# A change to a kernel

A Trainium2 kernel in Tile. Each change is traced through the code before it is run; then its result is given, and at the end why.

## The inputs

The reference program's inputs, by name, type and shape:

~~~text
x: float32 [4, 32, 32, 384]
L0_conv_w_q: float32 [384, 384]
L0_conv_b_q: float32 [384]
L0_conv_w_off0: float32 [3, 3, 64, 384]
L0_conv_b_off0: float32 [384]
L0_conv_ln_g: float32 [384]
L0_conv_ln_b: float32 [384]
L0_conv_w_offp: float32 [64, 2]
L0_conv_w_k: float32 [384, 384]
L0_conv_b_k: float32 [384]
L0_conv_w_v: float32 [384, 384]
L0_conv_b_v: float32 [384]
L0_conv_w_out: float32 [384, 384]
L0_conv_b_out: float32 [384]
L0_conv_rpe: float32 [63, 63, 6]
L1_conv_Wqkv: float32 [384, 1152]
L1_conv_Wg: float32 [384, 384]
L1_conv_bg: float32 [384]
L1_conv_Wconv: float32 [3, 3, 1, 384]
L1_conv_bconv: float32 [384]
L1_conv_Wproj: float32 [384, 384]
L1_conv_sim_alpha: float32 [1]
L1_conv_sim_beta: float32 [1]
L1_conv_group_gamma: float32 [1]
L3_conv_Wv: float32 [384, 384]
L3_conv_bv: float32 [384]
L3_conv_Wa: float32 [384, 81]
L3_conv_ba: float32 [81]
~~~

## The kernel

This version passes the check below. Parts that the changes do not touch are left out, as marked.

~~~python
from contextlib import ExitStack, contextmanager
import numpy as np
import concourse.bass as bass
import concourse.tile as tile
from concourse import mybir
from concourse.masks import make_identity
F32 = mybir.dt.float32
I32 = mybir.dt.int32
AF = mybir.ActivationFunctionType
ALU = mybir.AluOpType
AX = mybir.AxisListType
PSUM = bass.MemoryType.PSUM
DRAM = bass.MemoryType.DRAM
P = 128
NB, HW, C = 4, 32, 384
N = HW * HW
KC = C // P
NJ = N // P
G, GC = 6, 64
NH1, HD1 = 12, 32
M1 = N // 4
PW = HW + 2
NWIN = HW
WIN = HW // 2 + 2
TAB = NWIN + WIN - 1
UP = 2 * TAB - 1
WROW = HW + 4
NSTRIP = HW // 2
STRIP = UP * WROW
SLOTS = N + HW + 2
ROWP = 385
C_BQ, C_BOFF, C_BK, C_BOUT, C_BG, C_BCONV, C_WCONV = range(7)
NCOL = 6 + 9
R_LNG, R_LNB, R_BV0, R_BV3 = 0, C, 2 * C, 3 * C
R_BA = 4 * C
R_WOFFP = R_BA + 81
R_SCAL = R_WOFFP + 2 * GC
NROW = R_SCAL + 3
TRUNK_STEPS, FRONT_STEPS, LEAD = 1109.0, 714.0, 0.1
def bc(ap, axis, n):
    u = ap.unsqueeze(axis)
    shape = list(u.shape)
    shape[axis] = n
    return u.broadcast_to(shape)
class Net:
    def __init__(self, ctx, tc, a):
        self.tc, self.nc, self.a = tc, tc.nc, a
        nc = self.nc
        pool = lambda name, bufs, **kw: ctx.enter_context(
            tc.tile_pool(name=name, bufs=bufs, **kw)
# ... lines 51 to 60 left out
    def nm(self, base):
        self.n += 1
        return f"{base}_{self.n}"
    def ct(self, shape, name, dt=F32):
        return self.const.tile(shape, dt, tag=name, name=name)
    def big(self):
        return self.ps2.tile([P, N], F32, tag="big", name=self.nm("big"))
    def bank(self):
        return self.ps1.tile([P, 512], F32, tag="bank", name=self.nm("bank"))
    def consts(self):
        nc, a = self.nc, self.a
        self.ident = self.ct([P, P], "ident")
        make_identity(nc, self.ident)
        self.ones = self.ct([P, P], "ones")
        nc.gpsimd.memset(self.ones, 1.0)
        self.eps = self.ct([P, 2], "eps")
        for i, v in enumerate((1e-5, 1e-3)):
            nc.gpsimd.memset(self.eps[:, i : i + 1], v)
        self.cols = self.ct([P, KC, NCOL], "cols")
        nc.sync.dma_start(self.cols, a["cols"].rearrange("(k p) v -> p k v", p=P))
        self.boff = self.ct([P, KC, 2], "boff")
        src = a["cols"].rearrange("(k g c) v -> g c k v", g=2, c=GC)
        for g in range(2):
            for h in range(2):
                nc.scalar.dma_start(
                    self.boff[GC * h : GC * (h + 1), :, g], src[g, :, :, C_BOFF]
                )
        self.rows = self.ct([P, NROW], "rows")
# ... lines 89 to 103 left out
        nc.scalar.dma_start(self.wnorm, a["wnorm"].partition_broadcast(P))
        nc.vector.tensor_scalar(self.wnorm, self.wnorm, 0.2, None, ALU.mult)
        self.ref = self.ct([P, 2, NJ], "ref")
        nc.scalar.dma_start(self.ref, a["ref"])
# ... lines 108 to 120 left out
    def col(self, i, k):
        return self.cols[:, k, i : i + 1]
    def windows(self):
        nc, a = self.nc, self.a
        v = nc.vector
        half = self.dram.tile([G, UP, UP], F32, tag="half", name="half")
        self.strips = self.dram.tile([G * NSTRIP * STRIP, 1], F32, tag="strips", name="strips")
        with self.tc.tile_pool(name="tabs", bufs=1) as tp:
            t0 = tp.tile([TAB, G, TAB], F32, tag="t0", name="t0")
            t1 = tp.tile([TAB, G, TAB], F32, tag="t1", name="t1")
# ... lines 131 to 133 left out
            v.tensor_tensor(t1[0:n], t1[0:n], t0[0:n], ALU.add)
            v.tensor_scalar(t1[0:n], t1[0:n], 0.5, None, ALU.mult)
            for i, (t, m) in enumerate(((t0, TAB), (t1, n))):
                u = tp.tile([TAB, G, UP], F32, tag=f"u{i}", name=f"u{i}")
                v.tensor_copy(u[0:m, :, 0::2], t[0:m])
                odd = u[0:m, :, 1::2]
                v.tensor_tensor(odd, t[0:m, :, 0:n], t[0:m, :, 1:TAB], ALU.add)
                v.tensor_scalar(odd, odd, 0.5, None, ALU.mult)
                nc.scalar.dma_start(half[:, i::2, :].rearrange("g r c -> r g c"), u[0:m])
        dst = self.strips.rearrange("(g s r c) o -> g s r (c o)", g=G, s=NSTRIP, c=WROW)
        for g in range(G):
            row = half[g]
            src = bass.AP(row.tensor, row.offset, [[4, NSTRIP], [UP, UP], [1, WROW]])
            nc.scalar.dma_start(dst[g], src)
    def scratch(self):
        self.pairs = []
        for i in range(2):
            t = self.dram.tile([G * SLOTS, 2 * GC], F32, tag=f"pairs{i}", name=f"pairs{i}")
            self.pairs.append(t)
        dram = lambda name, shape: self.dram.tile(shape, F32, tag=name, name=name)
        self.x0 = [dram(f"x0_{i}", [C, N]) for i in range(2)]
# ... lines 155 to 162 left out
        self.skew = [
            self.dram.tile([NJ, P * ROWP], F32, tag=f"skew{i}", name=f"skew{i}")
            for i in range(2)
        ]
    def borders(self):
        nc = self.nc
        zero = self.ct([P, GC], "zero")
        nc.gpsimd.memset(zero, 0.0)
        top, tail = HW + 1, SLOTS - N - 1
        for t in self.pairs:
            v = t.rearrange("(g s) (y c) -> s g y c", g=G, y=2)
            for first, last, y in (
                (0, top, 0), (top + N, SLOTS, 0), (0, 1, 1), (1 + N, SLOTS, 1)
            ):
                nc.scalar.dma_start(v[first:last, :, y, :], bc(zero[0 : last - first], 1, G))
    def weights(self, name, lo=0):
        t = self.wts.tile([P, KC, C], F32, tag="w", name=self.nm("w"))
        src = self.a[name][:, lo : lo + C].rearrange("(k p) d -> p k d", p=P)
        self.nc.sync.dma_start(t, src)
        return t
    def conv_weights(self, k):
        t = self.wts.tile([P, KC, C], F32, tag="w", name=self.nm("w"))
        flat = t.rearrange("p k d -> p (k d)")
        self.nc.sync.dma_start(flat, self.a["w_off"][k * P : (k + 1) * P, :])
        return flat.rearrange("p (t c) -> p t c", t=9)
    def fetch(self, b):
        pass
    def fetch_w(self, name):
        pass
    def load(self):
        pass
    def layer0(self, b):
        if b == 0:
            for _ in self.front.layer0(b):
                pass
            self.done = self.ahead = 0.0
            self.fronts = (w for i in range(1, NB) for w in self.front.layer0(i))
    def layer1(self, b):
        pass
    def layer2(self):
        pass
    def layer3(self, b, out):
        for w in self.trunk.image(b, out):
            self.done += w / TRUNK_STEPS
            while self.ahead < self.done + LEAD:
                self.ahead += next(self.fronts, FRONT_STEPS) / FRONT_STEPS
        assert self.ahead >= min(b + 1, NB - 1)
class Lane:
    def __init__(self, net, side):
        self.net, self.side = net, side
    def __getattr__(self, name):
        return getattr(self.net, name)
    def wt(self, shape, tag, bufs=1, dt=F32):
        return self.work.tile(shape, dt, tag=tag, name=self.nm(tag), bufs=bufs)
    @contextmanager
    def scope(self, name):
        outer = self.__dict__.get("work")
        with self.tc.tile_pool(name=self.nm(name), bufs=1, side=self.side) as self.work:
            yield
        self.work = outer
    def stats(self, mv, x, k):
        v = self.nc.vector
        st = self.stat.tile([P, 2, 6], F32, tag="gn_st", name=self.nm("gn_st"), bufs=2)
        for h in range(2):
            v.bn_stats(st[:, h, :], x[:, k, h * 512 : (h + 1) * 512])
        v.bn_aggr(mv[:, k, :], st.rearrange("p h s -> p (h s)"))
    def moments(self):
        self.stat = self.work
        return self.wt([P, KC, 2], "gn_mv", 2)
    def norm(self, x, out, mv=None):
        nc = self.nc
        if mv is None:
            mv = self.moments()
            for k in range(KC):
                self.stats(mv, x, k)
        gmat = self.weights("gmat")
        near = [[k for k in range(KC) if abs(k - ko) <= 1] for ko in range(KC)]
        def groups(src):
            ps = self.bank()
            for ko in range(KC):
                for ki in near[ko]:
                    nc.tensor.matmul(
                        ps[:, ko : ko + 1],
                        gmat[:, ki, ko * P : (ko + 1) * P],
                        src[:, ki, :],
                        start=ki == near[ko][0],
                        stop=ki == near[ko][-1],
                    )
            return ps[:, 0:KC]
        mean = self.wt([P, KC], "gn_mean")
        nc.vector.tensor_scalar(mean, groups(mv[:, :, 0:1]), 1.0 / 12.0, None, ALU.mult)
        d = self.wt([P, KC, 1], "gn_d")
        d2 = d.rearrange("p k o -> p (k o)")
        m0 = mv[:, :, 0:1].rearrange("p k o -> p (k o)")
        v0 = mv[:, :, 1:2].rearrange("p k o -> p (k o)")
        nc.vector.tensor_tensor(d2, m0, mean, ALU.subtract)
        nc.vector.tensor_tensor(d2, d2, d2, ALU.mult)
        nc.vector.tensor_tensor(d2, d2, v0, ALU.add)
        rstd = self.wt([P, KC], "gn_rstd")
        nc.scalar.activation(
            rstd, groups(d), AF.Sqrt, bias=self.eps[:, 0:1], scale=1.0 / 12.0
        )
        nc.vector.reciprocal(rstd, rstd)
        for k in range(KC):
            src = x[:, k, :]
            if len(out.shape) == 4:
                src = src.rearrange("p (y x) -> p y x", y=HW)
            nc.vector.tensor_scalar(
                out[:, k],
                src,
                mean[:, k : k + 1],
                rstd[:, k : k + 1],
                ALU.subtract,
                ALU.mult,
            )
    def dense_t(self, w, src, ko, lo=0):
        nc = self.nc
        ps = self.big()
        for h in range(2):
            for ki in range(KC):
                if len(src.shape) == 4:
                    mov = src[:, ki, 1 + 16 * h : 17 + 16 * h, 1 : 1 + HW]
                else:
                    mov = src[:, ki, h * 512 : (h + 1) * 512]
                nc.tensor.matmul(
                    ps[:, h * 512 : (h + 1) * 512],
# ... lines 289 to 293 left out
        return ps
    def dense_n(self, src, w, j, lo=0, n=C):
        nc = self.nc
        ps = self.bank()
        for ki in range(KC):
            nc.tensor.matmul(
                ps[:, 0:n],
                src[:, ki, j * P : (j + 1) * P],
                w[:, ki, lo : lo + n],
                start=ki == 0,
                stop=ki == KC - 1,
            )
        return ps[:, 0:n]
class Front(Lane):
    def layer0(self, b):
        nc, v = self.nc, self.nc.vector
        with self.scope("l0"):
# ... lines 311 to 329 left out
            with self.scope("l0c"):
                w = self.weights("w_out")
                for ko in range(KC):
                    rows = slice(ko * P, (ko + 1) * P)
                    x = self.wt([P, N], "res", 2)
                    nc.sync.dma_start(x, self.x0[b % 2][rows, :])
# ... lines 336 to 339 left out
    def positions(self, oall):
        nc, v = self.nc, self.nc.vector
        NC = NJ * G
# ... lines 343 to 361 left out
        def floor(out, q, top):
            v.tensor_copy(qi, q)
            v.tensor_copy(out, qi)
            v.tensor_tensor(gt, out, q, ALU.is_gt)
            v.tensor_tensor(out, out, gt, ALU.subtract)
            v.tensor_scalar(out, out, float(top), 0.0, ALU.min, ALU.max)
        q, qc, fl, al = s("ix_q"), s("ix_qc"), s("ix_fl"), s("ix_al")
        v.tensor_scalar(q, pos, 0.5, None, ALU.add)
        v.tensor_scalar(qc, q, 0.0, float(HW + 1), ALU.max, ALU.min)
        floor(fl, qc, HW)
        v.tensor_tensor(al, q, fl, ALU.subtract)
        v.tensor_scalar(al, al, 0.0, 1.0, ALU.max, ALU.min)
        one = self.wt([P, 2, NC], "ix_one")
        v.tensor_scalar(one, al, -1.0, 1.0, ALU.mult, ALU.add)
        edge = self.wt([P, 2, NC], "ix_edge")
        v.tensor_scalar(edge[:, 0, :], fl[:, 0, :], 1.0, None, ALU.is_ge)
        v.tensor_scalar(edge[:, 1, :], fl[:, 0, :], float(HW - 1), None, ALU.is_le)
        wx = self.wt([P, 2, NC], "ix_wx")
        v.tensor_tensor(wx[:, 0, :], one[:, 0, :], edge[:, 0, :], ALU.mult)
# ... lines 381 to 388 left out
        def index(out, hi, lo, mul, which):
            v.scalar_tensor_tensor(fi2, hi, float(mul), lo, ALU.mult, ALU.add)
            v.tensor_tensor(fi, fi, bc(self.gofs[:, which, :], 1, NJ), ALU.add)
            v.tensor_copy(out, fi2)
# ... lines 393 to 397 left out
        f = self.f
        v.tensor_tensor(f[:, 0], u, fl, ALU.subtract)
        v.tensor_scalar(f[:, 1], f[:, 0], -1.0, 1.0, ALU.mult, ALU.add)
        v.tensor_scalar(q, fl, 0.25, None, ALU.mult)
        floor(qc, q, NSTRIP - 1)
        v.scalar_tensor_tensor(
            fl[:, 0, :], qc[:, 0, :], float(STRIP - 4), fl[:, 0, :], ALU.mult, ALU.add
        )
        index(self.widx[:, 0], fl[:, 1, :], fl[:, 0, :], WROW, 1)
        v.tensor_scalar(fi2, fi2, float(HW // 2 * WROW), None, ALU.add)
        v.tensor_copy(self.widx[:, 1], fi2)
        return w4, sidx
    def inputs0(self, b):
        nc, v = self.nc, self.nc.vector
        pairs = self.pairs[b % 2]
        xin = self.wt([P, NJ, C], "a12", 2)
        src = self.a["x"][b].rearrange("(j p) c -> p j c", p=P)
        for j in range(0, NJ, 2):
            nc.sync.dma_start(xin[:, j : j + 2, :], src[:, j : j + 2, :])
        x = self.wt([P, KC, N], "a12", 2)
        for j in range(NJ):
            ps = self.bank()
            for k in range(KC):
                nc.tensor.transpose(
                    ps[:, k * P : (k + 1) * P], xin[:, j, k * P : (k + 1) * P], self.ident
                )
            nc.scalar.copy(
# ... lines 425 to 434 left out
        for j in range(NJ):
            ps = self.bank()
            for k in range(KC):
                nc.tensor.transpose(
                    ps[:, k * P : (k + 1) * P], xh[:, k, j * P : (j + 1) * P], self.ident
                )
            xn = self.wt([P, C], "xn", 2)
# ... lines 442 to 450 left out
        for ko in range(KC):
            ps = self.dense_t(w, xh, ko)
            nc.scalar.activation(
                qpad[:, ko, 1 : 1 + HW, 1 : 1 + HW],
                ps.rearrange("p (y x) -> p y x", y=HW),
                AF.Identity,
                bias=self.col(C_BQ, ko),
            )
            yield 5
        oT = self.wt([P, KC, 2, N // 2], "a12", 2)
        for k in range(KC):
            ps = self.big().rearrange("p (g n) -> p g n", g=2)
            woff = self.conv_weights(k)
            for t in range(9):
                dy, dx = divmod(t, 3)
                for h in range(2):
                    for g in range(2):
                        ch = slice(GC * g, GC * (g + 1))
                        nc.tensor.matmul(
                            ps[GC * h : GC * (h + 1), g, :],
# ... lines 471 to 475 left out
            for g in range(2):
                nc.scalar.activation(
                    oT[:, k, g, :], ps[:, g, :], AF.Identity, bias=self.boff[:, k, g : g + 1]
                )
            yield 15
        oall = self.wt([P, NJ, C], "a12", 2)
        mv = self.wt([P, NJ, 2], "ln_mv")
        for j in range(NJ // 2):
            ps = self.big()
            for k in range(KC):
                for g in range(2):
                    at = (2 * k + g) * P
                    nc.tensor.transpose(
                        ps[:, at : at + P], oT[:, k, g, j * P : (j + 1) * P], self.ident
                    )
            for h in range(2):
# ... lines 492 to 500 left out
        nc.scalar.activation(
            rstd,
            mv[:, :, 1:2].rearrange("p j o -> p (j o)"),
            AF.Sqrt,
            bias=self.eps[:, 1:2],
        )
        v.reciprocal(rstd, rstd)
        for j in range(NJ):
            v.tensor_scalar(
# ... lines 510 to 512 left out
                rstd[:, j : j + 1],
                ALU.subtract,
                ALU.mult,
            )
# ... lines 517 to 529 left out
        def gather(j):
            gat = self.wt([P, G, 2, 2 * GC], "gat", 3)
            for g in range(G):
                nc.gpsimd.indirect_dma_start(
                    out=gat[:, g].rearrange("p l c -> p (l c)"),
                    out_offset=None,
                    in_=pairs[:, :],
                    in_offset=bass.IndirectOffsetOnAxis(
                        ap=sidx[:, j * G + g : j * G + g + 1], axis=0
                    ),
                )
            return gat
# ... lines 542 to 554 left out
        def turn(j, xs):
            ps = self.bank()
            for k in range(KC):
                t = nc.tensor.transpose(
                    ps[:, k * P : (k + 1) * P], xs[:, k * P : (k + 1) * P], self.ident
                )
                if k == 0:
                    pin(t)
            nc.scalar.copy(
                xsT[:, :, j * P : (j + 1) * P],
                ps[:, 0:C].rearrange("p (k n) -> p k n", k=KC),
            )
# ... lines 567 to 580 left out
        for ko in range(KC):
# ... lines 582 to 590 left out
    def load_keys(self, h):
        rows = slice((h % 2) * GC, (h % 2 + 1) * GC)
        self.nc.sync.dma_start(self.kz[h % 2][rows, :], self.k0[h * GC : (h + 1) * GC, :])
    def head0(self, h, q):
        nc, v = self.nc, self.nc.vector
        f, kz, va = self.f, self.kz[h % 2], self.va
        k, r0 = h // 2, (h % 2) * GC
        rows = slice(r0, r0 + GC)
        other = slice(GC - r0, 2 * GC - r0)
        HH, HN = HW // 2, N // 2
        both = self.qpad[:, k, 1 + HH * q : 1 + HH * (q + 1), 1 : 1 + HW]
# ... lines 602 to 604 left out
        for j in range(NJ):
            c = j * G + h
            win = self.wt([P, (HH + 1) * WROW], "win", 4)
            nc.gpsimd.indirect_dma_start(
                out=win,
                out_offset=None,
                in_=self.strips[:, :],
                in_offset=bass.IndirectOffsetOnAxis(
# ... lines 613 to 617 left out
            z = self.wt([P, HH, HW + 1], "z", 3)
            nc.scalar.activation(z, wv[:, 0:HH, 0 : HW + 1], AF.Copy, scale=sc(1, 1))
            v.scalar_tensor_tensor(
                z, wv[:, 1 : HH + 1, 0 : HW + 1], sc(0, 1), z, ALU.mult, ALU.add
            )
            lg = self.wt([P, HH, HW], "lg", 13)
            nc.scalar.activation(lg, z[:, :, 0:HW], AF.Copy, scale=sc(1, 0))
            v.scalar_tensor_tensor(lg, z[:, :, 1 : HW + 1], sc(0, 0), lg, ALU.mult, ALU.add)
            lf = lg.rearrange("p y x -> p (y x)")
            ps = self.bank()
            nc.tensor.matmul(ps, kz[:, j * P : (j + 1) * P], both, start=True, stop=True)
            v.tensor_tensor(lf, ps, lf, ALU.add)
            logits.append(lf)
            if j == 1:
                v.tensor_tensor(rmax, logits[0], lf, ALU.max)
# ... lines 633 to 635 left out
        NI = HN // P
        ps = self.bank()
        for i in range(NI):
            nc.tensor.transpose(
                ps[:, i * P : (i + 1) * P], rmax[:, i * P : (i + 1) * P], self.ident
            )
        top = self.wt([P, NI], "top", 2)
        v.tensor_reduce(top, ps.rearrange("p (i n) -> p i n", i=NI), AX.X, ALU.max)
        diag = self.wt([P, NI, P], "diag", 1)
        nc.gpsimd.tensor_tensor(diag, bc(self.ident, 1, NI), bc(top, 2, P), ALU.mult)
        ps = self.bank()
        nc.tensor.matmul(
            ps, self.ones, diag.rearrange("p i n -> p (i n)"), start=True, stop=True
        )
        tb = self.wt([P, HN], "tb", 2)
# ... lines 651 to 653 left out
        for j in range(NJ):
            lf = logits[j]
            v.tensor_tensor(lf, lf, tb, ALU.subtract)
            nc.scalar.activation(lf, lf, AF.Exp)
            for out, w in ((rows, va[:, j, h * GC : (h + 1) * GC]), (other, self.ones[:, 0:GC])):
                nc.tensor.matmul(po[out, :], w, lf, start=j == 0, stop=j == NJ - 1)
            if j % 2:
# ... lines 661 to 667 left out
    def over_sums(self, k):
        nc, v = self.nc, self.nc.vector
        t = self.wt([P, 2, NJ], "dens", 2)
        for r in range(2):
            h = 2 * k + r
            nc.sync.dma_start(t[:, r, :], self.den[h].rearrange("o (p i) -> (o p) i", p=P))
        v.reciprocal(t, t)
        for r in range(2):
            h = 2 * k + r
            nc.sync.dma_start(self.rden[h].rearrange("o (p i) -> (o p) i", p=P), t[:, r, :])
        HH, HN = HW // 2, N // 2
# ... lines 679 to 688 left out
class Trunk(Lane):
    def image(self, b, out):
        with self.scope("l1y"):
            self.q4, self.k4 = self.wt([P, N], "q4"), self.wt([P, N], "k4")
            self.xg = self.wt([P, N], "xg")
            yield from self.layer1(b)
            yield from self.layers23(b, out)
    def layer1(self, b):
        with self.scope("l1"):
            self.pair_tiles()
            with self.scope("l1a"):
                yield from self.inputs1(b)
            with self.scope("l1b"):
                self.load_sums(1)
                for p in range(NH1 // 2):
                    yield from self.pair(p)
    def inputs1(self, b):
# ... lines 706 to 714 left out
        for k in range(KC):
            xp = self.wt([P, HW + 1, HW + 1], f"xp{k}")
            nc.gpsimd.memset(xp[:, 0, :], 0.0)
            nc.gpsimd.memset(xp[:, 1:, 0:1], 0.0)
            ps = self.dense_t(w, xh, k)
            nc.scalar.activation(
                xp[:, 1:, 1:],
                ps.rearrange("p (y x) -> p y x", y=HW),
                AF.Identity,
                bias=self.col(C_BG, k),
            )
            acc = raw[:, k, :].rearrange("p (y x) -> p y x", y=HW // 2)
            for t in range(9):
                dy, dx = divmod(t, 3)
                tap = xp[:, dy : dy + HW - 1 : 2, dx : dx + HW - 1 : 2]
                wc = self.col(C_WCONV + t, k)
                if t == 0:
                    v.tensor_scalar(acc, tap, wc, self.col(C_BCONV, k), ALU.mult, ALU.add)
                else:
                    v.scalar_tensor_tensor(acc, tap, wc, acc, ALU.mult, ALU.add)
            pads.append(xp)
            yield 12
        wq, wk = self.weights("Wqkv"), self.weights("Wqkv", C)
        def queries_keys(ko):
            for w, dst in ((wq, self.qd), (wk, self.kd)):
                ps = self.dense_t(w, xh, ko)
                t = self.wt([P, N], "qk", 2)
                if dst is self.qd:
                    nc.scalar.mul(t, ps, HD1**-0.5)
                else:
                    v.tensor_copy(t, ps)
                nc.sync.dma_start(dst[ko * P : (ko + 1) * P, :], t)
        def values(js):
            for j in js:
                ps = self.dense_n(xh, wv, j)
                t = self.wt([P, C], "vn", 2)
                nc.scalar.copy(t, ps)
                nc.sync.dma_start(self.vd[j * P : (j + 1) * P, :], t)
# ... lines 753 to 757 left out
        inv = self.wt([KC * 32, N + M1], "inv")
        psx, psc = self.big(), self.bank()
        for k in range(KC):
            out = slice(32 * k, 32 * k + 32)
            sq = self.wt([P, N + M1], "sq", 2)
            nc.scalar.activation(
                sq[:, 0:N].rearrange("p (y x) -> p y x", y=HW), pads[k][:, 1:, 1:], AF.Square
            )
            nc.scalar.activation(sq[:, N:], raw[:, k, :], AF.Square)
            for ps, src in ((psx[:, 0:512], 0), (psx[:, 512:N], 512), (psc[:, 0:M1], N)):
                nc.tensor.matmul(
                    ps[out, :],
                    self.hsum,
                    sq[:, src : src + ps.shape[-1]],
                    start=True,
                    stop=True,
# ... lines 774 to 779 left out
        for part in (inv[:, 0:512], inv[:, 512:]):
            v.tensor_scalar(part, part, 1e-12, None, ALU.max)
            v.reciprocal(part, part)
        self.sums_step(0, st)
        queries_keys(2)
# ... lines 785 to 790 left out
        for k in range(KC):
            rows, heads = slice(k * P, (k + 1) * P), slice(32 * k, 32 * k + 32)
            ps, pc = self.big(), self.bank()
            for out, lo in ((ps[:, 0:512], 0), (ps[:, 512:N], 512), (pc[:, 0:M1], N)):
                nc.tensor.matmul(
# ... lines 796 to 800 left out
                )
            t = self.wt([P, N + M1], "sq", 2)
            v.tensor_tensor(
                t[:, 0:N].rearrange("p (y x) -> p y x", y=HW),
# ... lines 805 to 821 left out
    def pair_tiles(self):
        nc = self.nc
        self.qks = [[self.wt([P, N], f"{t}{i}") for t in ("qa", "ka")] for i in range(2)]
        self.gc = self.wt([P, M1], "gc")
        for r in range(2):
            rest = slice(64 * r + HD1, 64 * r + 64)
            for qa, ka in self.qks:
                nc.gpsimd.memset(qa[rest, :], 0.0)
                nc.gpsimd.memset(ka[rest, :], 1.0)
            nc.gpsimd.memset(self.xg[rest, :], 0.0)
            nc.gpsimd.memset(self.gc[rest, :], 0.0)
    def load_sums(self, p):
        ch = slice(p * 64, (p + 1) * 64)
        for h in range(2):
            rows = slice(64 * h, 64 * (h + 1))
            self.nc.sync.dma_start(self.q4[rows, :], self.qd[ch, :])
            self.nc.sync.dma_start(self.k4[rows, 0:512], self.kd[ch, h * 512 : (h + 1) * 512])
    def load_pair(self, p):
        for r in range(2):
            c0, r0 = (2 * p + r) * HD1, 64 * r
            for t, src in zip(self.qks[p % 2], (self.qd, self.kd)):
                self.nc.sync.dma_start(t[r0 : r0 + HD1, :], src[c0 : c0 + HD1, :])
    def load_lse(self, p):
        for r in range(2):
            row = 64 * r + HD1
            self.nc.sync.dma_start(
                self.qks[p % 2][0][row : row + 1, :], self.lse[p][r : r + 1, :]
            )
    def load_groups(self, p):
        nc = self.nc
        for r in range(2):
            c0, r0 = (2 * p + r) * HD1, 64 * r
            nc.sync.dma_start(self.xg[r0 : r0 + HD1, :], self.xgd[c0 : c0 + HD1, :])
            nc.sync.dma_start(self.gc[r0 : r0 + HD1, :], self.gcd[c0 : c0 + HD1, :])
    def sums_state(self):
        return [self.wt([P, 2, NJ], t) for t in ("nmax", "den")]
    def sums_step(self, i, st):
        nc, v = self.nc, self.nc.vector
        nmax, den = st
        ps = [self.big() for _ in range(2)]
        for h in range(2):
            for r in range(2):
                c = 2 * h + r
                rows = slice(HD1 * c, HD1 * (c + 1))
                nc.tensor.matmul(
                    ps[r][:, h * 512 : (h + 1) * 512],
# ... lines 868 to 872 left out
        for r in range(2):
            v.tensor_reduce(nmax[:, r, i : i + 1], ps[r], AX.X, ALU.max, negate=True)
            nc.scalar.activation(
                ps[r],
                ps[r],
                AF.Exp,
                bias=nmax[:, r, i : i + 1],
                accum_out=den[:, r, i : i + 1],
            )
    def sums_finish(self, p, st):
        nc, v = self.nc, self.nc.vector
        nmax, den = st
        d = self.wt([P, 2, NJ], "dsum")
        nc.scalar.activation(d, den, AF.Ln)
        v.tensor_tensor(d, nmax, d, ALU.subtract)
        ps = self.bank()
        nc.tensor.transpose(ps[0 : 2 * NJ, 0:P], d.rearrange("p r i -> p (r i)"), self.ident)
        row = self.wt([2 * NJ, P], "lrow")
        nc.scalar.copy(row, ps[0 : 2 * NJ, 0:P])
        nc.sync.dma_start(self.lse[p].rearrange("r (i n) -> (r i) n", i=NJ), row)
    def sims(self, p):
        nc = self.nc
        sim = self.wt([P, 2, 2, N], "sim")
        for h in range(2):
            for m in range(2):
                ps = self.big().rearrange("p (r n) -> p r n", r=2)
                for r in range(2):
                    rows = slice(64 * r, 64 * r + 64)
                    nc.tensor.matmul(
                        ps[:, r, :],
# ... lines 903 to 907 left out
                nc.scalar.activation(
                    sim[:, :, m, h * 512 : (h + 1) * 512],
                    ps,
                    AF.Sigmoid,
                    bias=self.rows[:, R_SCAL + 1 : R_SCAL + 2],
                    scale=self.rows[:, R_SCAL : R_SCAL + 1],
                )
        return sim
    def pair(self, p):
        nc, v = self.nc, self.nc.vector
        st = self.sums_state() if p + 1 < NH1 // 2 else None
        qa, ka = self.qks[p % 2]
        sim = self.sims(p)
        if p == 5:
            for k, t in enumerate((self.q4, self.k4, self.xg[0:64, :])):
                nc.sync.dma_start(t, self.yd[k * P : k * P + t.shape[0], :])
        vn = self.wt([P, NJ, 2 * HD1], "vp", 2)
# ... lines 925 to 934 left out
        def values(j, es, tot):
            rt = self.wt([P, 2], "rt", 2)
            v.scalar_tensor_tensor(rt, tot[:, :, 0], 1e-8, tot[:, :, 1], ALU.add, ALU.add)
            v.reciprocal(rt, rt)
            vs = self.wt([P, 2, HD1], "vs", 2)
            v.tensor_tensor(
                vs, vn[:, j].rearrange("p (r c) -> p r c", r=2), bc(rt, 2, HD1), ALU.mult
            )
            for h in range(2):
                for r in range(2):
                    r0 = HD1 * (2 * h + r)
                    nc.tensor.matmul(
                        av[r0 : r0 + HD1, :],
                        vs[:, r, :],
                        es[h][:, r, :],
                        start=j == 0,
                        stop=j == NJ - 1,
                    )
        for j in range(NJ):
            sg = self.wt([P, 2, 2, P], "sg", 2)
            nc.gpsimd.tensor_scalar(
                sg.rearrange("p r m n -> p (r m) n"),
                sim[:, :, :, j * P : (j + 1) * P].rearrange("p r m n -> p (r m) n"),
                self.gam[:, 0:1],
                1.0,
                ALU.mult,
                ALU.mult,
            )
            tot = self.wt([P, 2, 2], "tot", 2)
            es = []
            for h in range(2):
                cols = slice(h * 512, (h + 1) * 512)
                ps = self.big().rearrange("p (r n) -> p r n", r=2)
                for r in range(2):
                    rows = slice(64 * r, 64 * r + 64)
                    nc.tensor.matmul(
                        ps[:, r, :],
                        ka[rows, j * P : (j + 1) * P],
                        qa[rows, cols],
                        start=True,
                        stop=True,
                    )
                e = self.wt([P, 2, 512], "e", 4)
                nc.scalar.activation(e, ps, AF.Exp)
                es.append(e)
            for h in range(2):
                e = es[h]
                i0, i1 = 4 * h, 4 * h + 4
                mid = min(max(j, i0), i1)
                first = max(j + 1, i0)
                if first < i1:
                    n = i1 - first
                    tag = f"gn{n}" if h == j // 4 else f"gf{j}"
                    keep = self.wt([P, 2, n * P], tag)
                    for i in range(first, i1):
                        kept[j, i] = keep[:, :, (i - first) * P : (i - first + 1) * P]
                for r in range(2):
                    ps = self.bank()
                    for i in range(i0, mid):
                        nc.tensor.transpose(
                            ps[:, (i - i0) * P : (i - i0 + 1) * P], kept[i, j][:, r, :], self.ident
                        )
                    if mid < i1:
                        for m in range(2):
                            nc.tensor.matmul(
                                ps[:, (mid - i0) * P :],
                                sg[:, r, m, :],
                                sim[:, r, m, mid * P : i1 * P],
                                start=m == 0,
                                stop=m == 1,
                            )
                    if first < i1:
                        nc.scalar.copy(keep[:, r, :], ps[:, (first - i0) * P :])
                    v.scalar_tensor_tensor(
                        e[:, r, :], ps, self.gam[:, 1:2], e[:, r, :], ALU.add, ALU.mult,
                        accum_out=tot[:, r, h : h + 1],
                    )
                if h == 0 and st:
                    for i in (0, 1) if j == 0 else (j + 1,):
                        if i < NJ:
                            self.sums_step(i, st)
            if late:
                values(*late.pop())
            late.append((j, es, tot))
            if st and j == NJ - 1:
                self.sums_finish(p + 1, st)
                self.load_lse(p + 1)
                if p + 2 < NH1 // 2:
                    self.load_sums(p + 2)
            yield 14
        values(*late.pop())
        y = self.wt([P, 512], "y")
        nc.scalar.copy(y, av)
        out = self.yd[p * 64 : (p + 1) * 64, :] if p < 5 else self.xg[64:P, :]
        for h in range(2):
            nc.sync.dma_start(out[:, h * 512 : (h + 1) * 512], y[64 * h : 64 * h + 64, :])
    def layers23(self, b, out):
        with self.scope("l23"):
            self.x = self.wt([P, KC, N], "x")
            yield from self.out1(b)
            yield from self.layer2()
            yield from self.layer3(b, out)
    def out1(self, b):
        nc, v = self.nc, self.nc.vector
        for k in range(KC):
            nc.scalar.dma_start(self.x[:, k, :], self.x1[b % 2][k * P : (k + 1) * P, :])
        w = self.weights("Wproj")
        y = (self.q4, self.k4, self.xg)
        self.mv = [self.moments() for _ in range(2)]
        ps = {}
        def part(ko, ks):
            if ko not in ps:
                ps[ko] = self.big()
            for h in range(2):
                for ki in ks:
                    nc.tensor.matmul(
                        ps[ko][:, h * 512 : (h + 1) * 512],
                        w[:, ki, ko * P : (ko + 1) * P],
                        y[ki][:, h * 512 : (h + 1) * 512],
                        start=ki == 0,
                        stop=ki == KC - 1,
                    )
        part(0, (0, 1))
        part(1, (0, 1))
        for ko in range(KC):
            part(ko, (2,) if ko < 2 else (0, 1, 2))
            v.tensor_tensor(self.x[:, ko, :], ps[ko], self.x[:, ko, :], ALU.add)
            self.stats(self.mv[0], self.x, ko)
            yield 6
    def layer2(self):
        nc, v = self.nc, self.nc.vector
        with self.scope("l2"):
            xp = self.wt([P, KC, HW, HW + 4], "xp")
            for lo in (0, HW + 2):
                nc.gpsimd.memset(xp[:, :, :, lo : lo + 2], 0.0)
            self.norm(self.x, xp[:, :, :, 2 : 2 + HW], self.mv[0])
            yield 15
            band = self.weights("band")
            num, den = [], []
            for k in range(KC):
                sq = self.wt([P, HW, HW + 4], "sq", 2)
                nc.scalar.activation(sq, xp[:, k], AF.Square)
                t = self.wt([P, HW, HW + 2], "t")
                d = self.wt([P, HW, HW], "d", KC)
                v.tensor_tensor(t, sq[:, :, 0 : HW + 2], sq[:, :, 1 : HW + 3], ALU.add)
                v.tensor_tensor(d, t[:, :, 0:HW], t[:, :, 2 : HW + 2], ALU.add)
                v.tensor_tensor(d, d, sq[:, :, 4 : HW + 4], ALU.add)
                for lo in (0, HW - 2):
                    e = d[:, :, lo : lo + 2]
                    v.tensor_tensor(e, e, bc(self.wnorm[:, lo : lo + 2], 1, HW), ALU.mult)
                den.append(d.rearrange("p y x -> p (y x)"))
                ps = self.big()
                for h in range(2):
                    for i in range(5):
                        nc.tensor.matmul(
                            ps[:, h * 512 : (h + 1) * 512],
                            self.ident,
                            xp[:, k, 16 * h : 16 * h + 16, i : i + HW],
                            start=i == 0,
                            stop=i == 4,
                        )
                s = self.wt([P, N], "s", KC)
                nc.scalar.activation(s, ps, AF.Square)
                num.append(s)
                yield 12
            def box20(src, ko):
                ps = self.big()
                near = [k for k in range(KC) if abs(k - ko) <= 1]
                for q in range(2):
                    for k in near:
                        nc.tensor.matmul(
                            ps[:, q * 512 : (q + 1) * 512],
                            band[:, k, ko * P : (ko + 1) * P],
                            src[k][:, q * 512 : (q + 1) * 512],
                            start=k == near[0],
                            stop=k == near[-1],
                        )
                return ps
            dns = []
            for ko in range(KC):
                ps = box20(den, ko)
                none = self.wt([P, N], "none", 2)
                v.tensor_scalar(none, ps, 0.0, None, ALU.is_equal)
                dn = self.wt([P, N], "dn", KC)
                v.scalar_tensor_tensor(dn, ps, 5.0, none, ALU.mult, ALU.add)
                x = self.x[:, ko, :]
                nc.gpsimd.tensor_tensor(x, none, x, ALU.add)
                dns.append(dn)
            for ko in range(KC):
                psn, dn, x = box20(num, ko), dns[ko], self.x[:, ko, :]
                v.reciprocal(dn, dn)
                v.tensor_tensor(dn, psn, dn, ALU.mult)
                v.tensor_tensor(x, dn, x, ALU.add)
                self.stats(self.mv[1], self.x, ko)
                yield 14
    def layer3(self, b, out):
        nc, v = self.nc, self.nc.vector
        skew = self.skew[b % 2]
        with self.scope("l3"):
            xh = self.wt([P, KC, N], "xh")
            urow = self.wt([P, NJ, ROWP], "urow")
            nc.gpsimd.memset(urow, 0.0)
            apad = self.wt([81, PW, PW], "apad")
            nc.gpsimd.memset(apad, 0.0)
            w = self.weights("Wv")
            self.norm(self.x, xh, self.mv[1])
            yield 15
            attn = self.wt([P, NJ, 81], "attn")
            for j in range(NJ):
                ps = self.dense_n(xh, self.wa, j, n=81)
                v.tensor_tensor(attn[:, j, :], ps, self.rows[:, R_BA : R_BA + 81], ALU.add)
            av = attn.rearrange("p j (a q) -> p (j a) q", q=9)
            red = self.wt([P, NJ * 9], "red")
            v.tensor_reduce(red, av, AX.X, ALU.max)
            v.tensor_tensor(av, av, bc(red, 2, 9), ALU.subtract)
            af = attn.rearrange("p j a -> p (j a)")
            nc.scalar.activation(af, af, AF.Exp)
            v.tensor_reduce(red, av, AX.X, ALU.add)
            v.reciprocal(red, red)
            v.tensor_tensor(av, av, bc(red, 2, 9), ALU.mult)
            vals = self.wt([P, NJ, C], "vals")
            def values(js):
                for j in js:
                    ps = self.dense_n(xh, w, j)
                    v.tensor_tensor(
                        vals[:, j, :], ps, self.rows[:, R_BV3 : R_BV3 + C], ALU.add
                    )
            values(range(NJ // 2))
            ps = self.big()
            for j in range(NJ):
                nc.tensor.transpose(
                    ps[0:81, j * P : (j + 1) * P], attn[:, j, :], self.ident
                )
            nc.scalar.copy(
                apad[:, 1 : 1 + HW, 1 : 1 + HW],
                ps[0:81, :].rearrange("p (y x) -> p y x", y=HW),
            )
            yield 30
            ps = self.bank()
            nc.vector.memset(ps, 0.0)
            for i in range(5):
                for h in range(2):
                    for odd in range(2):
                        q = 2 * i + odd
                        if q > 8:
                            continue
                        oy, ox = q // 3 - 1, q % 3 - 1
                        y0, x0 = 1 - oy + 16 * h, 1 - ox
                        r0 = 64 * h + 32 * odd
                        nc.tensor.matmul(
                            ps[r0 : r0 + 25, :],
                            self.sel[:, q, :],
                            apad[:, y0 : y0 + 16, x0 : x0 + HW],
                            start=i == 0,
                            stop=q > 6,
                        )
            ut = self.wt([P, N // 2], "ut")
            nc.scalar.copy(ut, ps)
            ps = self.bank()
            for j in range(NJ // 2):
                nc.tensor.transpose(
                    ps[:, j * P : (j + 1) * P], ut[:, j * P : (j + 1) * P], self.ident
                )
            uv = ps.rearrange("p (j h o u) -> p h j o u", h=2, o=2, u=32)
            us = self.wt([P, 2, NJ // 2, 25], "us")
            for h in range(2):
                nc.scalar.copy(us[:, h], uv[:, h, :, 0, 0:25])
                v.tensor_tensor(us[:, h], us[:, h], uv[:, h, :, 1, 0:25], ALU.add)
            us = us.rearrange("p h j u -> p (h j) u")
            yield 20
            mt = self.wt([P, NJ, C], "mt")
            xm = self.xmask.rearrange("p (y x) -> p y x", y=5)
            lo = P - 2 * HW - 2
            for j in range(NJ):
                eng = nc.sync if j % 2 == 0 else nc.scalar
                v.tensor_tensor(
                    urow[:, j, lo : lo + 5 * HW].rearrange("p (y x) -> p y x", y=5)[:, :, 0:5],
                    us[:, j, :].rearrange("p (y x) -> p y x", y=5),
                    xm,
                    ALU.mult,
                )
                eng.dma_start(skew[j].rearrange("(p c) -> p c", p=P), urow[:, j, :])
                row = skew[j]
                eng.dma_start(
                    mt[:, j, :], bass.AP(row.tensor, row.offset, [[C, P], [1, C]])
                )
            values(range(NJ // 2, NJ))
            ys = []
            for i in range(NJ):
                pt = self.big()
                for k in range(KC):
                    nc.tensor.transpose(
                        pt[:, k * P : (k + 1) * P], self.x[:, k, i * P : (i + 1) * P], self.ident
                    )
                y = self.wt([P, C], "y", NJ)
                nc.scalar.copy(y, pt[:, 0:C])
                ys.append(y)
            yield 20
            for i in range(NJ):
                ps = self.bank()
                near = [j for j in range(NJ) if abs(i - j) <= 1]
                for j in near:
                    c0 = P * (i - j) + P
                    nc.tensor.matmul(
                        ps[:, 0:C],
                        mt[:, j, c0 : c0 + P],
                        vals[:, j, :],
                        start=j == near[0],
                        stop=j == near[-1],
                    )
                y = ys[i]
                v.tensor_tensor(y, ps[:, 0:C], y, ALU.add)
                nc.sync.dma_start(out[i * P : (i + 1) * P, :], y)
                yield 4
def layouts(i):
    f32 = lambda t: np.ascontiguousarray(t, dtype=np.float32)
    d = {"x": f32(i["x"].reshape(NB, N, C))}
    for name in ("w_q", "w_k", "w_v", "w_out"):
        d[name] = f32(i["L0_conv_" + name])
    for name in ("Wqkv", "Wg", "Wproj"):
        d[name] = f32(i["L1_conv_" + name])
    for name in ("Wv", "Wa"):
        d[name] = f32(i["L3_conv_" + name])
    vec = [i["L0_conv_" + n] for n in ("b_q", "b_off0", "b_k", "b_out")]
    vec += [i["L1_conv_" + n] for n in ("bg", "bconv")]
    d["cols"] = f32(
        np.concatenate([np.stack(vec, 1), i["L1_conv_Wconv"].reshape(9, C).T], 1)
    )
    d["rows"] = f32(
        np.concatenate(
# ... lines 1265 to 1278 left out
    c = np.arange(C)
    d["gmat"] = f32(c[:, None] // 12 == c[None, :] // 12)
    d["band"] = f32((c[:, None] >= c[None, :] - 10) & (c[:, None] <= c[None, :] + 9))
    p = np.arange(P)
    d["blk"] = f32(p[:, None] // HD1 == p[None, :] // HD1)
    x = np.arange(HW)
    d["wnorm"] = f32([np.sum(np.abs(x - k) <= 2) for k in range(HW)])
# ... lines 1286 to 1288 left out
    e = np.arange(-2, 3)
    ok = ((p % HW)[:, None] + e >= 0) & ((p % HW)[:, None] + e < HW)
    d["xmask"] = f32(np.broadcast_to(ok[:, None, :], (P, 5, 5)).reshape(P, 25))
    sel = np.zeros((9, 9, 9, 25), np.float32)
    for a in range(9):
# ... lines 1294 to 1298 left out
def kernel(**inputs):
# ... lines 1300 to 1303 left out
    a = {
        k: nc.dram_tensor(f"in_{k}", v.shape, F32, kind="ExternalInput").ap()
        for k, v in arrays.items()
    }
    out = nc.dram_tensor("out_0", (NB, N, C), F32, kind="ExternalOutput").ap()
# ... lines 1309 to 1323 left out
~~~

## The check

Each version is built for the chip and then run in the instruction-level simulator with its race detector on. The run must end, and the outputs must be finite and agree with the reference within bounds. A version can fail by a data race, a semaphore race, a deadlock, NaN or inf, wrong values, a read of memory that it has not written, or a refusal by the build. The simulator fills memory that was never written with NaN and refuses most reads of bytes that still belong to an earlier tile. Tile gives a tile its slot at its first write; tiles of one tag take their slots in the order in which the code first writes them, while other ready work may be reordered; a deadlock over slots is found when the kernel is built.

## Change 1, to the kernel above

~~~diff
--- before.py
+++ after.py
@@ -1071,10 +1071,28 @@
             yield 15
             band = self.weights("band")
             num, den = [], []
-            for k in range(KC):
-                sq = self.wt([P, HW, HW + 4], "sq", 2)
+            def squares(k):
+                sq = self.wt([P, HW, HW + 4], "sq", 3)
                 nc.scalar.activation(sq, xp[:, k], AF.Square)
-                t = self.wt([P, HW, HW + 2], "t")
+                two = self.wt([P, HW, HW + 2], "t", 2)
+                v.tensor_tensor(two, xp[:, k, :, 0 : HW + 2], xp[:, k, :, 1 : HW + 3], ALU.add)
+                ps = self.big()
+                for h in range(2):
+                    rows = slice(16 * h, 16 * h + 16)
+                    for i, src in enumerate(
+                        (two[:, rows, 0:HW], two[:, rows, 2 : 2 + HW], xp[:, k, rows, 4 : 4 + HW])
+                    ):
+                        nc.tensor.matmul(
+                            ps[:, h * 512 : (h + 1) * 512],
+                            self.ident,
+                            src,
+                            start=i == 0,
+                            stop=i == 2,
+                        )
+                s = self.wt([P, N], "s", KC)
+                nc.scalar.activation(s, ps, AF.Square)
+                num.append(s)
+                t = self.wt([P, HW, HW + 2], "t", 2)
                 d = self.wt([P, HW, HW], "d", KC)
                 v.tensor_tensor(t, sq[:, :, 0 : HW + 2], sq[:, :, 1 : HW + 3], ALU.add)
                 v.tensor_tensor(d, t[:, :, 0:HW], t[:, :, 2 : HW + 2], ALU.add)
@@ -1083,20 +1101,6 @@
                     e = d[:, :, lo : lo + 2]
                     v.tensor_tensor(e, e, bc(self.wnorm[:, lo : lo + 2], 1, HW), ALU.mult)
                 den.append(d.rearrange("p y x -> p (y x)"))
-                ps = self.big()
-                for h in range(2):
-                    for i in range(5):
-                        nc.tensor.matmul(
-                            ps[:, h * 512 : (h + 1) * 512],
-                            self.ident,
-                            xp[:, k, 16 * h : 16 * h + 16, i : i + HW],
-                            start=i == 0,
-                            stop=i == 4,
-                        )
-                s = self.wt([P, N], "s", KC)
-                nc.scalar.activation(s, ps, AF.Square)
-                num.append(s)
-                yield 12
             def box20(src, ko):
                 ps = self.big()
                 near = [k for k in range(KC) if abs(k - ko) <= 1]
@@ -1111,22 +1115,38 @@
                         )
                 return ps
             dns = []
-            for ko in range(KC):
+            def denominator(ko):
                 ps = box20(den, ko)
-                none = self.wt([P, N], "none", 2)
-                v.tensor_scalar(none, ps, 0.0, None, ALU.is_equal)
-                dn = self.wt([P, N], "dn", KC)
+                none = self.wt([P, HW * (HW + 4)], "sq", 3)[:, 0:N]
+                nc.scalar.activation(none, ps, AF.Sign)
+                nc.scalar.activation(
+                    none, none, AF.Identity, bias=self.ones[:, 0:1], scale=-1.0
+                )
+                dn = self.wt([P, N], "dn", 2)
                 v.scalar_tensor_tensor(dn, ps, 5.0, none, ALU.mult, ALU.add)
                 x = self.x[:, ko, :]
                 nc.gpsimd.tensor_tensor(x, none, x, ALU.add)
-                dns.append(dn)
+                r = xp[:, ko].rearrange("p y x -> p (y x)")[:, 0:N]
+                nc.scalar.activation(r, dn, AF.Ln)
+                nc.scalar.activation(r, r, AF.Exp, scale=-1.0)
+                v.tensor_tensor(dn, dn, r, ALU.mult)
+                v.scalar_tensor_tensor(r, dn, 2.0, r, ALU.subtract, ALU.mult)
+                dns.append(r)
+            squares(0)
+            yield 10
+            squares(1)
+            denominator(0)
+            yield 16
+            squares(2)
+            denominator(1)
+            yield 16
+            denominator(2)
             for ko in range(KC):
                 psn, dn, x = box20(num, ko), dns[ko], self.x[:, ko, :]
-                v.reciprocal(dn, dn)
                 v.tensor_tensor(dn, psn, dn, ALU.mult)
-                v.tensor_tensor(x, dn, x, ALU.add)
+                v.tensor_tensor(x, x, dn, ALU.subtract)
                 self.stats(self.mv[1], self.x, ko)
-                yield 14
+                yield 12
     def layer3(self, b, out):
         nc, v = self.nc, self.nc.vector
         skew = self.skew[b % 2]
~~~

### Trace

1. Hunks in order; all sit in `Trunk.layer2`.
 - Hunk 1 turns the first `for k` loop into `squares(k)`. Tag "sq" goes from 2 to 3 slots and "t" from 1 to 2. A new pair-sum tile `two` takes tag "t". The row sum on `ps` (tag "big") drops from five matmuls per half to three, and moves ahead of the `d` chain.
 - Hunk 2 removes the old matmul block and its `yield 12`.
 - Hunk 3 turns the denominator loop into `denominator(ko)`. `none` moves to tag "sq" and is made by Sign and Identity. "dn" goes from 3 slots to 2. The reciprocal becomes Ln, Exp and a correction, kept in `r`, a view of `xp`. The calls are interleaved with yields of 10, 16 and 16. The last loop subtracts and yields 12.

2. Is the row sum still five taps? `two[c] = xp[c] + xp[c+1]`, with c from 0 to 33, read from `0 : HW + 2` and `1 : HW + 3` of a 36-wide row. For output column x the matmuls add `two[x]` (taps x, x+1), `two[x+2]` (taps x+2, x+3) and `xp[x+4]`. At x=31 the highest reads are `two[33]` and `xp[35]`, both inside. For h=1, `rows` is 16 to 31. Each moving operand is [128, 16, 32], 512 columns, into one 2 KiB bank. `start=i == 0` and `stop=i == 2` match the three terms, and the two halves of `ps` are separate banks. The Trainium skill on PSUM wants `first_mm` on the first matmul of a group; that holds per bank here. The sum is unchanged.

3. Is every byte of `xp` written before `two` reads it? Columns 0–1 and 34–35 come from the two memsets, and 2–33 from `self.norm(self.x, xp[:, :, :, 2 : 2 + HW], ...)`. Yes, through the same tile.

4. Tag "t": the writes run two0, t0, two1, t1, two2, t2 over two slots. two1 takes whichever slot is freed first, two0's or t0's, and t1 the next one freed. two0's last readers are the PE matmuls of `squares(0)`; t0's last reader is the add `t[:, :, 2 : HW + 2]`. Could the matmuls need something later? They need `self.ident`, `two0`, `xp` and one "big" slot, all earlier. No cycle forms through "t".

5. Tag "sq", three slots: sq0, sq1, none0, sq2, none1, none2. sq2 takes sq0's slot (last read by the `d` add of `squares(0)`), none1 takes sq1's, and none2 takes whichever slot is freed first, none0's or sq2's. none0's last reader is the gpsimd add into `x`, issued in `denominator(0)`; sq2's is the `d` add of `squares(2)`. Both shapes are 32·36 = 1152 floats, and `none` uses the first 1024, which Sign writes fully before any read. Every predecessor's last reader precedes its successor in the code.

6. Tag "dn", two slots: dn2 takes dn0's slot. Is dn0 still wanted by the last loop? `dns.append(r)` replaces `dns.append(dn)`, so the final loop holds the `xp` view. dn0's last reader is `v.scalar_tensor_tensor(r, dn, 2.0, r, ...)` inside `denominator(0)`. That is safe.

7. Overwriting `xp`: `r` is the first 1024 of the 1152 floats of `xp[:, ko]`. Is any old value read later? `squares(k)` reads only `xp[:, k]`: Square, the `two` add and the third matmul. Calls run S0, S1, D0, S2, D1, D2. D0 writes plane 0, and S2 reads plane 2. D1 writes plane 1 after S1; D2 writes plane 2 after S2. `box20` reads `den`, `num` and `band`, never `xp`. The ACT write of `r` against the PE and DVE reads is a write-after-read on one tile, which Tile orders.

8. Are the `den` entries there? `near` for ko=0 is [0, 1], and S0, S1 have run. For ko=1 it is [0, 1, 2], and S2 precedes D1. For ko=2 it is [1, 2]. `num` is complete before the last loop. No index runs past the lists.

9. Arithmetic of `none`: `ps` sums squares with positive weights, so Sign gives 1 or 0. Identity with scale -1 and bias `self.ones[:, 0:1]` gives 0 or 1, equal to the old `is_equal`. `dn = 5*ps + none` is therefore positive, so Ln meets no zero. Bias `ones` is memset in `consts`.

10. Reciprocal: r0 = exp(-ln dn), near 1/dn. Then `dn*r0` goes into `dn`, and `(dn*r0 - 2)*r0` is minus the Newton step (2 - dn·r0)·r0. So `r` is about -1/dn. Does the sign carry through? The last loop forms `psn * r = -psn/dn`, and `v.tensor_tensor(x, x, dn, ALU.subtract)` adds psn/dn back. The Trainium skill measures exp errors of at most hundreds of ULP; the Newton step squares such a relative error. Where `dn` is 1, r0 is 1 and r is -1. Values agree.

11. Operand rules: Sign on ACT may read PSUM. The DVE ops have at most one PSUM input (`ps` with SBUF `none`, `psn` with SBUF `r`). The gpsimd add has `none` and `x` in SBUF. In-place ops overlap exactly. The Trainium skill names sign among the shipped functions. ACT and DVE both read `ps` in one bank; Tile serializes same-bank pairs of engines.

12. "big" slots: each `squares` and `denominator` call, and each last-loop trip, holds one tile, freed by instructions in the same call (Square, or Sign plus the DVE op, or the multiply). No tile stays open across a yield, so front work in between cannot be caught behind one.

13. `band` is held across yields while the front may take tag "w". Could moved yields let the front take one more weight tile and close a cycle? Steps from the `band` load to its last use were 12·3 + 14·2 = 64; now 10+16+16+12+12 = 66. Layer 2's total is 15+42+36 = 93 against 15+36+42 = 93, so `TRUNK_STEPS` and the assertion stand. The steps after layer 2 are 15+30+20+20+32 = 117, so, taking the constant 1109 as the total, layer 2 ends at 992 of 1109. Its last `band` use follows about step 980, where `done + LEAD` is near 0.984: still short of the next image. The front's tail there is the end of heads and `w_out`, about one front step different from before. The slot count of "w" and the front's exact yields are left out, so this leaves a small residue rather than a fault.

14. Space: "sq" +4608, "t" +4352, "none" −8192, "dn" −4096 bytes per partition: −3328. It shrinks.

15. Weighing: no printed line leads to a race, unwritten read, illegal operand or wrong value. The riskiest new access is the write of `r` into `xp[:, ko]` while another plane is still unread; it is closed by `squares(k)` reading only `xp[:, k]` and running before `denominator(k)`. The remaining doubt is the shifted interleaving with the front's "w" tiles, and the table functions in the simulator. A pass is expected.

Verdict before the run: it passes the check (chance of passing: 85 in 100).

### Result

The version passed the check. It also gave the right result on a Trainium2 chip.

## Why change 1 passed

A near version produced NaN or inf:

~~~text
NonfiniteError: dt.float32@big_2112_9102_set:[[1024, 128], [1, 1024]]_scaled_and_biased has 131072 nonfinite elements, 100%
~~~

From that version to this one:

~~~diff
--- before.py
+++ after.py
@@ -1119,5 +1119,8 @@
                 ps = box20(den, ko)
                 none = self.wt([P, HW * (HW + 4)], "sq", 3)[:, 0:N]
-                nc.scalar.activation(none, ps, AF.Relu, bias=self.ones[:, 0:1], scale=-3e38)
+                nc.scalar.activation(none, ps, AF.Sign)
+                nc.scalar.activation(
+                    none, none, AF.Identity, bias=self.ones[:, 0:1], scale=-1.0
+                )
                 dn = self.wt([P, N], "dn", 2)
                 v.scalar_tensor_tensor(dn, ps, 5.0, none, ALU.mult, ALU.add)
~~~

The most delicate spot is the zero mask `none`: it must be 1 where `ps` is 0, 0 elsewhere, and stay finite on the way. `nc.scalar.activation(none, ps, AF.Sign)` first brings sums of squares of any size to 0 or 1. `scale=-1.0` with a bias of 1 then turns that into 1 or 0. Hence `dn` is positive and `Ln` meets no zero.

The near version formed `-3e38 * ps + 1` before Relu. The fp32 maximum is about 3.4e38, so the product overflows to minus infinity once `ps` exceeds about 1.13. The message names a "big" value, `scaled_and_biased`, with 131072 = 128 × 1024 nonfinite elements, 100%: the affine result of the whole `ps` tile, not the output of Relu. That every `ps` value is so large is inferred from the 100%.

The deciding rule comes from the message: the check refuses a nonfinite affine intermediate. The skill page on ScalarE supports the order, `func(scale * in + bias)`, with the affine in fp32. The near version's outcome on a chip is not shown. The old kernel was protected by `v.tensor_scalar(none, ps, 0.0, None, ALU.is_equal)`, which scales nothing.

The trace in hindsight. The forecast was right. Step 9 decided the mask: Sign gives 1 or 0, Identity inverts it, and `dn` stays positive. It did not name the overflow that another scaling would bring, which this version does not have. Steps 5 to 7 closed slot reuse and the `r` view of `xp`; recounted, they hold, as do step 13's 64, 66 and 93 and step 14's −3328 bytes. Step 13's view of the front and its "w" slots rested on left-out lines, and step 10 had no measured error for Ln. The pass settles both doubts for this version in the check, and the right chip result supports the values there.

To carry over. When a comparison with zero is replaced by a ScalarE activation, check that `scale * in + bias` stays finite in fp32 over the input's whole range, even where the function would clamp the result afterwards.
